# A change to a kernel

A Trainium2 kernel in raw Bass. Each change is traced through the code before it is run; then its result is given, and at the end why.

## The inputs

From the reference program:

~~~python
kernel_name = 'mk_prb_d1_jaxref_r4_d9dd17'
~~~

The reference program's inputs, by name, type and shape:

~~~text
L0_attn_x: float32 [8, 1024, 256]
L0_attn_Wq: float32 [256, 256]
L0_attn_Wk: float32 [128, 256]
L0_attn_Wv: float32 [128, 256]
L0_attn_Wo: float32 [256, 256]
L0_attn_bo: float32 [256]
L0_ffn_weight_q: int8 [256, 256]
L0_ffn_weight_scale: float32 [256]
L0_ffn_bias: float32 [256]
~~~

## The kernel

This version passes the check below. Parts that the changes do not touch are left out, as marked.

~~~python
from contextlib import ExitStack
import numpy as np
import concourse.bass as bass
import concourse.mybir as mybir
from concourse.alu_op_type import AluOpType as ALU
F32 = mybir.dt.float32
BF16 = mybir.dt.bfloat16
I8 = mybir.dt.int8
I32 = mybir.dt.int32
ACT = mybir.ActivationFunctionType
AX_X = mybir.AxisListType.X
P = 128
BATCH, SEQ, EMBED = 8, 1024, 256
HEADS, KV_HEADS, HEAD_DIM = 16, 8, 16
GROUP = HEADS // KV_HEADS
TOKENS = BATCH * SEQ
TILES = TOKENS // P
UNITS = BATCH * KV_HEADS
BLOCKS = SEQ // P
HALF = SEQ // 2
EC = EMBED // P
PARTS = 3
QK_CHUNKS = 3
PAIRS = ((3, 0, 0, 0, 1), (2, 1, 0, 0, 1), (1, 2, 0, 0, 0))
SPLIT_ROWS = sum(p[0] for p in PAIRS) * HEAD_DIM
ALIBI_ROWS = 3 * BLOCKS
ROW_K = SPLIT_ROWS + ALIBI_ROWS
MAX_ROWS = 2
COL_K = ROW_K + MAX_ROWS
# ... lines 30 to 32 left out
Q_MAX = 127.0
# ... lines 34 to 39 stand in the diff
PBUFS = 4
SLOTS = 2 * BLOCKS
ROW_SET = 3 + 1 + GROUP * 3 + 1
COL_SET = ROW_SET + GROUP * MAX_ROWS
def alibi_rows():
    tok = np.arange(SEQ)
    block, inside = tok // P, tok % P
# ... lines 47 to 53 stand in the diff
    dist = -abs(np.arange(P)[:, None] - np.arange(P)[None, :]).astype(np.float64)
# ... lines 55 to 57 left out
def build(nc, x, wqk_t, wv_t, wo_t, w8_t, w_scale, bias_attn, bias_lin, q_alibi, k_alibi, diag,
          eye, parts_dram, out):
    ctx = ExitStack()
    with ctx:
        def sb(name, shape, dt=F32):
            return ctx.enter_context(nc.sbuf_tensor(name, shape, dt))
        def sem(name):
            return ctx.enter_context(nc.semaphore(name))
        wqk = sb("wqk", [P, EC, QK_CHUNKS * P])
        wv = sb("wv", [P, EC, P])
        wo = sb("wo", [P, EC, EMBED])
        w8_words = sb("w8_words", [P, EC, EMBED // 4], I32)
        w8 = sb("w8", [P, EC, EMBED], BF16)
        wscale = sb("wscale", [P, EMBED])
        bias = sb("bias", [P, EMBED])
        bias2 = sb("bias2", [P, EMBED])
        eye_f = sb("eye_f", [P, P])
        eye_b = sb("eye_b", [P, P], BF16)
        half_pow = sb("half_pow", [P, 1])
        base = sb("base", [P, RING, EMBED])
# ... lines 78 to 80 left out
        xn = sb("xn", [P, 2, EMBED])
# ... lines 82 to 95 stand in the diff
        d_row = sb("d_row", [P, 2, GROUP * P], BF16)
        k_col = sb("k_col", [P, 2, SEQ], BF16)
        q_col = sb("q_col", [P, 2, GROUP, SEQ], BF16)
# ... lines 99 to 101 left out
        neg_max = sb("neg_max", [P, 2, MAX_ROWS * BLOCKS], BF16)
        neg_max_t = sb("neg_max_t", [MAX_ROWS * BLOCKS, 2, P], BF16)
        probs = sb("probs", [P, PBUFS, GROUP, SEQ])
# ... lines 105 to 121 stand in the diff
        xn_ready = sem("xn_ready")
        xscale_ready = sem("xscale_ready")
        xq_ready = sem("xq_ready")
        xn_turned = sem("xn_turned")
        xn_t_ready = sem("xn_t_ready")
        qkv_made = sem("qkv_made")
# ... lines 128 to 134 stand in the diff
        lin_made = sem("lin_made")
        lin_scaled = sem("lin_scaled")
        base_ready = sem("base_ready")
# ... lines 138 to 140 left out
        row_scores = sem("row_scores")
# ... lines 142 to 144 left out
        max_t_ready = sem("max_t_ready")
# ... lines 146 to 151 left out
        att_normed = sem("att_normed")
        att_tile_ready = sem("att_tile_ready")
        att_turned = sem("att_turned")
        att_t_ready = sem("att_t_ready")
# ... lines 156 to 162 stand in the diff
            eng.wait_ge(s, value)
        def wait_apart(eng, s, value):
            if isinstance(value, int) and value <= 0:
                return
            if not isinstance(value, int):
                eng.wait_ge(consts_loaded, CONSTS)
            eng.wait_ge(s, value)
# ... lines 170 to 178 left out
        def run_units(eng, unit):
            for first, end, prep, prev, proj, row_heads, row_set in SEGMENTS:
                flags = dict(prep=prep, prev=prev, proj=proj, row_heads=row_heads, row_set=row_set)
                if end - first == 1:
                    unit(first, first % 2, flags)
                else:
                    assert (end - first) % 2 == 0
# ... lines 186 to 202 stand in the diff
        @block.sync
        def _(sp):
            def load_x(t):
                sp.dma_start(base[:, bass.ds(t % RING, 1), :].rearrange("p a d -> p (a d)"),
# ... lines 207 to 213 stand in the diff
            def load_set(u, k_dst, q_dst, d_dst, k_rows, done):
                g, tok = u % KV_HEADS, (u // KV_HEADS) * SEQ
# ... lines 216 to 239 left out
            def place_max(u, par, e):
                wait_apart(sp, max_t_ready, GROUP * u + e + 1)
                for m in range(MAX_ROWS):
                    sp.dma_start(q_col[ROW_K + m:ROW_K + m + 1, par, e, :].rearrange(
# ... lines 244 to 306 stand in the diff
        def _(pool):
# ... lines 308 to 310 left out
            pool.wait_ge(consts_loaded, CONSTS)
# ... lines 312 to 314 left out
            def find_rstd(t, par):
                wait_apart(pool, stats_ready, 2 * (t + 1))
                wait_apart(pool, xn_ready, t - 1)
                pool.tensor_scalar(rstd[:, par, 0:1], mean_var[:, par, 1:2], LN_EPS, 1.0, ALU.add,
                                   ALU.mult).then_inc(rstd_ready, 1)
# ... lines 320 to 392 stand in the diff
                dve.bn_aggr(mean_var[:, par, :], stats[:, par, :]).then_inc(stats_ready, 1)
            def normalise(t, par):
                dve.wait_ge(stats_ready, 2 * t + 2)
                dve.wait_ge(rstd_ready, 2 * (t + 1))
                wait(dve, xq_ready, 3 * (t - 1))
                wait(dve, xn_turned, t - 1)
                dve.tensor_scalar(xn[:, par, :], x_at(t), mean_var[:, par, 0:1], rstd[:, par, 1:2],
                                  ALU.subtract, ALU.mult).then_inc(xn_ready, 1)
            def find_scale(t, par):
                dve.wait_ge(xn_ready, t + 1)
                wait(dve, lin_scaled, t - 1)
                dve.tensor_reduce(amax[:, par, :], xn[:, par, :], AX_X, ALU.max,
                                  apply_absolute_value=True).then_inc(xscale_ready, 1)
                dve.wait_ge(xscale_ready, 3 * t + 1)
                dve.tensor_scalar(xscale[:, par, :], amax[:, par, :], Q_EPS, 1.0 / Q_MAX, ALU.max,
# ... lines 408 to 424 stand in the diff
                    wait(dve, max_split, 2 * (n - 1))
                dve.tensor_reduce(row_max[:, e, qb:qb + 1], ps_row[qb % 2][:, :], AX_X,
                                  ALU.max).then_inc(row_max_found, 1)
            def split_max(n, e):
                dve.wait_ge(row_max_found, BLOCKS * (n + 1))
                wait(dve, max_turned, n - 1)
                dve.tensor_scalar(neg_max[:, e, 0:BLOCKS], row_max[:, e, :], -1.0, None,
                                  ALU.mult).then_inc(max_split, 1)
                dve.wait_ge(max_split, 2 * n + 1)
                dve.scalar_tensor_tensor(out=neg_max[:, e, BLOCKS:2 * BLOCKS], in0=row_max[:, e, :],
# ... lines 435 to 443 stand in the diff
                turned = ps_work[:, :].rearrange("p (s e h c) -> p e h s c", s=4, e=GROUP, h=2)
                dve.reciprocal(rsum[:, :, :],
                               ps_work[:, :].rearrange("p (s j c) -> p s j c", s=4, j=4)[
                                   :, :, :, HEAD_DIM:HEAD_DIM + 1].rearrange(
                                       "p s j c -> p s (j c)")).then_inc(rsum_ready, 1)
                dve.wait_ge(rsum_ready, u + 1)
                for e in range(GROUP):
                    dst = att[:, bass.ds(u // KV_HEADS % 2 * BLOCKS, BLOCKS),
                              bass.ds(u % KV_HEADS * GROUP * HEAD_DIM + e * HEAD_DIM, HEAD_DIM)]
                    sums = rsum[:, :, 2 * e:2 * e + 2].rearrange("p s h -> p h s").unsqueeze(3)
                    dve.tensor_tensor(dst.rearrange("p (h s) c -> p h s c", h=2),
# ... lines 455 to 466 stand in the diff
                for s in range(SLOTS):
                    if s < BLOCKS and f["row_heads"] >= 1:
                        reduce_block(GROUP * u + 3, 1, s)
# ... lines 470 to 533 stand in the diff
                    wait(act, pv_done, BLOCKS * u + c - PBUFS + 1)
                for h in range(2):
                    act.wait_ge(col_scores, 2 * SLOTS * u + 2 * s + h + 1)
                    act.activation(probs[:, c % PBUFS, e, h * HALF:(h + 1) * HALF], ps_col[h][:, :],
                                   ACT.Exp, scale=SCALE).then_inc(exp_done, 1)
            def keep_pv(u):
# ... lines 540 to 549 stand in the diff
                for s in range(SLOTS):
# ... lines 551 to 615 stand in the diff
                q = q_row[0:ROW_K, par, e, qb * P:(qb + 1) * P]
                for h in range(2):
                    here = ps_row[qb % 2][:, h * HALF:(h + 1) * HALF]
                    mm = pe.matmul(here, q, k_row[0:ROW_K, par, h * HALF:(h + 1) * HALF], start=True,
                                   stop=(h != diag_half))
                    if h == diag_half:
                        mm = pe.matmul(here[:, diag_at:diag_at + P], eye_b[:, :],
                                       d_row[:, par, e * P:(e + 1) * P], start=False, stop=True)
# ... lines 624 to 643 stand in the diff
                k = k_col[0:COL_K, par, c * P:(c + 1) * P]
                for h in range(2):
                    wait(pe, exp_done, 2 * SLOTS * u + 2 * s + h - 1)
# ... lines 647 to 652 left out
            def pv_block(u, par, c):
# ... lines 654 to 661 left out
                mm.then_inc(pv_done, 1)
            def turn_pv(u):
                pe.wait_ge(pv_copied, u + 1)
                for s in range(4):
# ... lines 666 to 685 stand in the diff
                    col_block(u, par, s)
                    if s < BLOCKS and f["row_heads"] >= 1:
                        row_block(GROUP * u + 3, 1 - par, 1, s)
                    if s >= BLOCKS and f["row_heads"] >= 2:
                        if s == BLOCKS:
                            wait_row_set(u + 2, par)
                        row_block(GROUP * u + 4, par, 0, s - BLOCKS)
                    if s == 1 and f["prev"]:
# ... lines 694 to 750 stand in the diff
# ... lines 751 to 771 left out
    parts_dram = nc.dram_tensor("parts_dram", (QK_CHUNKS * P, PARTS, TOKENS), BF16).ap()
# ... lines 773 to 776 left out
~~~

## The check

Each version is built for the chip and then run in the instruction-level simulator with its race detector on. The run must end, and the outputs must be finite and agree with the reference within bounds. A version can fail by a data race, a semaphore race, a deadlock, NaN or inf, wrong values, a read of memory that it has not written, or a refusal by the build. The simulator fills memory that was never written with NaN and refuses most reads of bytes that still belong to an earlier tile.

## Change 1, to the kernel above

~~~diff
--- before.py
+++ after.py
@@ -34,6 +34,8 @@
 ROUND = 12582912.0
 SCALE = HEAD_DIM ** -0.5
 PREP_AHEAD = 11
+FIRST_TILES = 9
+BULK_TILES = 8
 OUT_BEHIND = 9
 RING = 32
 ATT_RING = 16
@@ -47,7 +49,7 @@
     onehot = (block[None, :] == np.arange(BLOCKS)[:, None]).astype(np.float64)
     far = np.arange(BLOCKS)[:, None] - block[None, :]
     q = np.stack([2.0 ** -(1 + e) * np.concatenate([onehot, onehot, onehot * inside])
-                  for e in range(GROUP)])
+                  for e in range(GROUP)], 1)
     one = np.concatenate([-float(P) * abs(far), np.sign(far) * inside[None, :], -np.sign(far) * 1.0])
     k = np.stack([np.concatenate([4.0 ** -g * one, np.ones((MAX_ROWS, SEQ))])
                   for g in range(KV_HEADS)])
@@ -82,14 +84,14 @@
         amax = sb("amax", [P, 2, 1])
         xscale = sb("xscale", [P, 2, 1])
         xinv = sb("xinv", [P, 2, 1])
+        xclip = sb("xclip", [P, EMBED])
         xround = sb("xround", [P, EMBED])
-        xint = sb("xint", [P, EMBED])
         xq = sb("xq", [P, 2, EMBED], BF16)
         xn_t = sb("xn_t", [P, EC, P])
         xq_t = sb("xq_t", [P, EC, P], BF16)
-        rest = sb("rest", [P, QK_CHUNKS * P])
+        rest = sb("rest", [P, 2, QK_CHUNKS * P])
         parts = sb("parts", [P, 2, PARTS, QK_CHUNKS * P], BF16)
-        lin = sb("lin", [P, EMBED])
+        lin = sb("lin", [P, 2, EMBED])
         v_all = sb("v_all", [P, RING, P])
         k_row = sb("k_row", [P, 2, SEQ], BF16)
         q_row = sb("q_row", [P, 2, GROUP, SEQ], BF16)
@@ -105,17 +107,20 @@
         pv_out = sb("pv_out", [P, HALF])
         rsum = sb("rsum", [P, 4, 4])
         att = sb("att", [P, ATT_RING, EMBED])
-        att_tile = sb("att_tile", [P, EMBED])
-        att_t = sb("att_t", [P, EC, P])
+        att_tile = sb("att_tile", [P, 2, EMBED])
+        att_t = sb("att_t", [P, 2, EC, P])
         out_tile = sb("out_tile", [P, 2, EMBED])
         ps_row = [ctx.enter_context(nc.psum_tensor(f"ps_row{i}", [P, SEQ], F32)) for i in range(2)]
         ps_col = [ctx.enter_context(nc.psum_tensor(f"ps_col{i}", [P, HALF], F32)) for i in range(2)]
         ps_pv = ctx.enter_context(nc.psum_tensor("ps_pv", [P, HALF], F32))
         ps_work = ctx.enter_context(nc.psum_tensor("ps_work", [P, HALF], F32))
-        work_b = ps_work[:, :].bitcast(BF16)
+        early = [(ps_row[i][:, 0:HALF], ps_row[i][:, HALF:SEQ]) for i in range(2)]
+        work = (ps_work[:, :], ps_work[:, :])
         consts_loaded = sem("consts_loaded")
+        alibi_loaded = sem("alibi_loaded")
         consts_made = sem("consts_made")
         w8_ready = sem("w8_ready")
+        first_x_loaded = [sem(f"first_x_loaded{i}") for i in range(2)]
         x_loaded = sem("x_loaded")
         stats_ready = sem("stats_ready")
         rstd_ready = sem("rstd_ready")
@@ -128,7 +133,8 @@
         v_kept = sem("v_kept")
         high_ready = sem("high_ready")
         rest_ready = sem("rest_ready")
-        parts_ready = sem("parts_ready")
+        middle_ready = sem("middle_ready")
+        low_ready = sem("low_ready")
         parts_stored = sem("parts_stored")
         xq_turned = sem("xq_turned")
         xq_t_ready = sem("xq_t_ready")
@@ -156,7 +162,8 @@
         projected = sem("projected")
         out_ready = sem("out_ready")
         out_stored = [sem(f"out_stored{i}") for i in range(2)]
-        CONSTS = 16 * 16
+        CONSTS = 16 * 8
+        ALIBI = 16 * 2
         def wait(eng, s, value):
             if isinstance(value, int) and value <= 0:
                 return
@@ -186,17 +193,12 @@
                     with eng.Fori(first, end - 1, 2) as u0:
                         for j in range(2):
                             unit(u0 + j, (first + j) % 2, flags)
-        def prepare_first(eng, prepare):
-            prepare(0, 0)
-            with eng.Fori(1, PREP_AHEAD - 1, 2) as t0:
+        def staggered(eng, first, end, step):
+            step(first, None, first % 2)
+            with eng.Fori(first + 1, end - 1, 2) as t0:
                 for j in range(2):
-                    prepare(t0 + j, (1 + j) % 2)
-        def project_last(eng, project):
-            first = UNITS - OUT_BEHIND
-            with eng.Fori(first, TILES - 1, 2) as t0:
-                for j in range(2):
-                    project(t0 + j, (first + j) % 2)
-            project(TILES - 1, (TILES - 1) % 2)
+                    step(t0 + j, t0 + j - 1, (first + 1 + j) % 2)
+            step(None, end - 1, end % 2)
         def bank_half(block):
             return block // (BLOCKS // 2), (block % (BLOCKS // 2)) * P
         block = ctx.enter_context(nc.Block())
@@ -207,7 +209,7 @@
                              x[bass.ds(t * P, P), :]).then_inc(x_loaded, 16)
             def store_parts(t, par):
                 wait_apart(sp, parts_stored, 16 * QK_CHUNKS * t)
-                wait_apart(sp, parts_ready, 2 * (t + 1))
+                wait_apart(sp, low_ready, t + 1)
                 for c in range(QK_CHUNKS):
                     sp.dma_start(parts_dram[c * P:(c + 1) * P, :, bass.ds(t * P, P)],
                                  parts[:, par, :, c * P:(c + 1) * P]).then_inc(parts_stored, 16)
@@ -244,63 +246,74 @@
                         "p (a r) -> p a r", a=BLOCKS),
                         neg_max_t[m * BLOCKS:(m + 1) * BLOCKS, e, :]).then_inc(
                             col_set_loaded[par], 16)
-            for dst, src in ((wqk, wqk_t), (wv, wv_t), (wo, wo_t), (w8_words, w8_t)):
+            sp.dma_start(base[:, 0, :], x[0:P, :]).then_inc(first_x_loaded[0], 16)
+            sp.dma_start(eye_f[:, :], eye).then_inc(consts_loaded, 16)
+            sp.dma_start(base[:, 1:BULK_TILES, :],
+                         x[P:BULK_TILES * P, :].rearrange("(t p) d -> p t d", p=P)).then_inc(
+                             first_x_loaded[1], 16)
+            for dst, src in ((wqk, wqk_t), (wv, wv_t), (w8_words, w8_t), (wo, wo_t)):
                 sp.dma_start(dst[:, :, :], src.rearrange("(c p) n -> p c n", p=P)).then_inc(
                     consts_loaded, 16)
             for dst, src in ((wscale, w_scale), (bias, bias_attn), (bias2, bias_lin)):
                 sp.dma_start(dst[:, :], src.unsqueeze(0).broadcast_to([P, EMBED])).then_inc(
                     consts_loaded, 16)
-            sp.dma_start(eye_f[:, :], eye).then_inc(consts_loaded, 16)
-            for s in range(2):
-                for e in range(GROUP):
-                    for dst in (q_row, q_col):
-                        sp.dma_start(dst[SPLIT_ROWS:ROW_K, s, e, :], q_alibi[e]).then_inc(
-                            consts_loaded, 16)
-            load_x(0)
-            def prepare(t, par):
-                wait_apart(sp, x_loaded, 16 * (t + 1))
-                load_x(t + 1)
-                store_parts(t, par)
-            prepare_first(sp, prepare)
-            wait_apart(sp, parts_stored, 16 * QK_CHUNKS * PREP_AHEAD)
+            load_x(BULK_TILES)
+            for dst in (q_row, q_col):
+                sp.dma_start(dst[SPLIT_ROWS:ROW_K, :, :, :].rearrange("r s e n -> r s (e n)"),
+                             q_alibi.rearrange("r e n -> r (e n)").unsqueeze(1).broadcast_to(
+                                 [ALIBI_ROWS, 2, GROUP * SEQ])).then_inc(alibi_loaded, 16)
+            def next_x(t):
+                wait_apart(sp, x_loaded, 16 * (t - BULK_TILES))
+                load_x(t)
+            store_parts(0, 0)
+            with sp.Fori(1, BULK_TILES - 2, 2) as t0:
+                for j in range(2):
+                    store_parts(t0 + j, (1 + j) % 2)
+            store_parts(BULK_TILES - 1, (BULK_TILES - 1) % 2)
+            sp.wait_ge(parts_stored, 16 * QK_CHUNKS * BULK_TILES)
             load_row_set(0, 0)
+            next_x(9)
+            store_parts(8, 0)
             load_row_set(1, 1)
             load_col_set(0, 0)
+            next_x(10)
+            store_parts(9, 1)
             place_max(0, 0, 0)
+            store_parts(10, 0)
             place_max(0, 0, 1)
-            wait_apart(sp, row_scores, GROUP * BLOCKS)
+            sp.wait_ge(row_scores, GROUP * BLOCKS)
             load_row_set(2, 0)
             def unit(u, par, f):
                 if f["prep"]:
                     if f["proj"]:
                         wait_apart(sp, out_ready, u - OUT_BEHIND)
-                    wait_apart(sp, x_loaded, 16 * (u + PREP_AHEAD))
-                    if not (isinstance(u, int) and u == 0):
-                        load_x(u + PREP_AHEAD)
+                    next_x(u + PREP_AHEAD)
                 not_last = not (isinstance(u, int) and u == UNITS - 1)
                 if not_last:
                     wait_apart(sp, col_scores, 2 * SLOTS * u)
                     load_col_set(u + 1, 1 - par)
                     place_max(u + 1, 1 - par, 0)
-                if f["prep"]:
-                    store_parts(u + PREP_AHEAD, (par + PREP_AHEAD) % 2)
+                if f["proj"]:
+                    store_out(u - OUT_BEHIND, (par + OUT_BEHIND) % 2)
                 if not_last:
                     place_max(u + 1, 1 - par, 1)
                 if f["row_set"]:
                     wait_apart(sp, row_scores, BLOCKS * GROUP * (u + 2))
-                    if f["prep"]:
-                        wait_apart(sp, parts_stored, 16 * QK_CHUNKS * (u + PREP_AHEAD))
-                    else:
-                        wait_apart(sp, parts_stored, 16 * QK_CHUNKS * TILES)
+                    wait_apart(sp, parts_stored,
+                               16 * QK_CHUNKS * (u + PREP_AHEAD if f["prep"] else TILES))
                     load_row_set(u + 3, 1 - par)
-                if f["proj"]:
-                    store_out(u - OUT_BEHIND, (par + OUT_BEHIND) % 2)
+                if f["prep"]:
+                    store_parts(u + PREP_AHEAD, (par + PREP_AHEAD) % 2)
             def store_out(t, par):
                 wait_apart(sp, out_ready, t + 1)
                 sp.dma_start(out[bass.ds(t * P, P), :], out_tile[:, par, :]).then_inc(
                     out_stored[par], 16)
             run_units(sp, unit)
-            project_last(sp, store_out)
+            first = TILES - OUT_BEHIND
+            with sp.Fori(first, TILES - 2, 2) as t0:
+                for j in range(2):
+                    store_out(t0 + j, (first + j) % 2)
+            store_out(TILES - 1, (TILES - 1) % 2)
             for s in out_stored:
                 wait_apart(sp, s, 16 * TILES // 2)
         @block.gpsimd
@@ -320,73 +333,69 @@
                 wait_apart(pool, rstd_ready, 2 * t + 1)
                 pool.tensor_tensor(rstd[:, par, 1:2], rstd[:, par, 0:1], half_pow[:, :],
                                    ALU.pow).then_inc(rstd_ready, 1)
-            def quantise(t, par):
-                wait_apart(pool, xscale_ready, 3 * (t + 1))
-                wait_apart(pool, xq_ready, 3 * t)
-                pool.tensor_scalar(xround[:, :], xn[:, par, :], xinv[:, par, :], ROUND, ALU.mult,
-                                   ALU.add).then_inc(xq_ready, 1)
-                wait_apart(pool, xq_ready, 3 * t + 1)
-                pool.tensor_scalar(xint[:, :], xround[:, :], -ROUND, 1.0, ALU.add,
-                                   ALU.mult).then_inc(xq_ready, 1)
-                wait_apart(pool, xq_ready, 3 * t + 2)
-                wait_apart(pool, xq_turned, t - 1)
-                pool.tensor_scalar(xq[:, par, :], xint[:, :], Q_MAX, -Q_MAX - 1, ALU.min,
-                                   ALU.max).then_inc(xq_ready, 1)
-            def split_rest(t, par):
-                wait_apart(pool, rest_ready, t + 1)
-                wait_apart(pool, parts_stored, 16 * QK_CHUNKS * (t - 1))
-                pool.tensor_copy(parts[:, par, 1, :], rest[:, :]).then_inc(parts_ready, 1)
-                wait_apart(pool, parts_ready, 2 * t + 1)
-                pool.tensor_tensor(parts[:, par, 2, :], rest[:, :], parts[:, par, 1, :],
-                                   ALU.subtract).then_inc(parts_ready, 1)
-            def add_linear(t):
+            def find_low(t, par):
+                wait_apart(pool, middle_ready, t + 1)
+                pool.tensor_tensor(parts[:, par, 2, :], rest[:, par, :], parts[:, par, 1, :],
+                                   ALU.subtract).then_inc(low_ready, 1)
+            def add_linear(t, par):
+                here = base[:, bass.ds(t % RING, 1), :].rearrange("p a d -> p (a d)")
                 wait_apart(pool, lin_scaled, t + 1)
-                here = base[:, bass.ds(t % RING, 1), :].rearrange("p a d -> p (a d)")
-                pool.tensor_tensor(lin[:, :], lin[:, :], wscale[:, :], ALU.mult).then_inc(
-                    base_ready, 1)
                 pool.tensor_tensor(here, here, bias[:, :], ALU.add).then_inc(base_ready, 1)
-                wait_apart(pool, base_ready, 3 * t + 2)
-                pool.tensor_tensor(here, here, lin[:, :], ALU.add).then_inc(base_ready, 1)
+                wait_apart(pool, base_ready, 2 * t + 1)
+                pool.tensor_tensor(here, here, lin[:, par, :], ALU.add).then_inc(base_ready, 1)
             def gather_v(u, par):
                 wait_apart(pool, pv_done, BLOCKS * (u - 1))
                 src = v_all[:, bass.ds((u // KV_HEADS) % (RING // BLOCKS) * BLOCKS, BLOCKS),
                             bass.ds(u % KV_HEADS * HEAD_DIM, HEAD_DIM)]
                 pool.tensor_copy(v_unit[:, par, :, 0:HEAD_DIM], src).then_inc(v_unit_ready, 1)
-            def take_att(t):
-                wait_apart(pool, att_turned, t)
-                pool.tensor_copy(att_tile[:, :], att[:, bass.ds(t % ATT_RING, 1), :].rearrange(
+            def take_att(t, par):
+                wait_apart(pool, att_turned, t - 1)
+                pool.tensor_copy(att_tile[:, par, :], att[:, bass.ds(t % ATT_RING, 1), :].rearrange(
                     "p a d -> p (a d)")).then_inc(att_tile_ready, 1)
-            def prepare(t, par):
-                find_rstd(t, par)
-                quantise(t, par)
-                split_rest(t, par)
-                add_linear(t)
-            prepare_first(pool, prepare)
-            wait_apart(pool, v_kept, BLOCKS)
+            find_rstd(0, 0)
+            find_rstd(1, 1)
+            def first_step(new, old, par):
+                if new is not None and not (isinstance(new, int) and new + 1 < 2):
+                    find_rstd(new + 1, 1 - par)
+                if old is not None:
+                    find_low(old, 1 - par)
+                    add_linear(old, 1 - par)
+            staggered(pool, 0, FIRST_TILES, first_step)
+            for t in range(FIRST_TILES, PREP_AHEAD):
+                if t > FIRST_TILES:
+                    find_rstd(t, t % 2)
+                find_low(t, t % 2)
+                add_linear(t, t % 2)
             gather_v(0, 0)
             def unit(u, par, f):
+                t, tpar = u + PREP_AHEAD, (par + PREP_AHEAD) % 2
+                if f["proj"]:
+                    wait_apart(pool, att_normed, GROUP * (u - 1))
+                    take_att(u - OUT_BEHIND, (par + OUT_BEHIND) % 2)
                 if not (isinstance(u, int) and u == UNITS - 1):
                     wait_apart(pool, v_kept, u + PREP_AHEAD if f["prep"] else TILES)
                     gather_v(u + 1, 1 - par)
-                if f["proj"]:
-                    wait_apart(pool, att_normed, GROUP * (u - 1))
-                    take_att(u - OUT_BEHIND)
                 if f["prep"]:
-                    prepare(u + PREP_AHEAD, (par + PREP_AHEAD) % 2)
+                    find_rstd(t, tpar)
+                    find_low(t, tpar)
+                    add_linear(t, tpar)
             run_units(pool, unit)
-            def last(t, par):
-                wait_apart(pool, att_normed, GROUP * UNITS)
-                take_att(t)
-            project_last(pool, last)
+            def last_step(new, old, par):
+                if new is not None:
+                    wait_apart(pool, att_normed, GROUP * UNITS)
+                    take_att(new, par)
+            staggered(pool, TILES - OUT_BEHIND, TILES, last_step)
         @block.vector
         def _(dve):
-            dve.wait_ge(consts_loaded, CONSTS)
-            dve.tensor_copy(w8[:, :, :], w8_words[:, :, :].bitcast(I8)).then_inc(w8_ready, 1)
-            dve.tensor_copy(eye_b[:, :], eye_f[:, :]).then_inc(w8_ready, 1)
             def x_at(t):
                 return base[:, bass.ds(t % RING, 1), :].rearrange("p a d -> p (a d)")
             def find_stats(t, par):
-                dve.wait_ge(x_loaded, 16 * (t + 1))
+                if isinstance(t, int) and t < BULK_TILES:
+                    dve.wait_ge(first_x_loaded[min(t, 1)], 16)
+                elif t is not None and not isinstance(t, int) or t >= BULK_TILES:
+                    wait(dve, x_loaded, 16 * (t - BULK_TILES + 1))
+                stats_of(t, par)
+            def stats_of(t, par):
                 wait(dve, rstd_ready, 2 * (t - 1))
                 dve.bn_stats(stats[:, par, :], x_at(t)).then_inc(stats_ready, 1)
                 wait_apart(dve, stats_ready, 2 * t + 1)
@@ -408,17 +417,51 @@
                                   ALU.mult).then_inc(xscale_ready, 1)
                 dve.wait_ge(xscale_ready, 3 * t + 2)
                 dve.reciprocal(xinv[:, par, :], xscale[:, par, :]).then_inc(xscale_ready, 1)
-            def find_rest(t, par):
+            def quantise(t, par):
+                dve.wait_ge(xscale_ready, 3 * (t + 1))
+                wait(dve, xq_ready, 3 * t)
+                dve.tensor_scalar(xclip[:, :], xn[:, par, :], xinv[:, par, :], Q_MAX, ALU.mult,
+                                  ALU.min).then_inc(xq_ready, 1)
+                dve.wait_ge(xq_ready, 3 * t + 1)
+                dve.tensor_scalar(xround[:, :], xclip[:, :], -Q_MAX - 1, ROUND, ALU.max,
+                                  ALU.add).then_inc(xq_ready, 1)
+                dve.wait_ge(xq_ready, 3 * t + 2)
+                wait(dve, xq_turned, t - 1)
+                dve.tensor_scalar(xq[:, par, :], xround[:, :], -ROUND, None,
+                                  ALU.add).then_inc(xq_ready, 1)
+            def find_rest(t, par, bank):
                 dve.wait_ge(high_ready, t + 1)
-                wait(dve, parts_ready, 2 * t)
-                dve.tensor_tensor(rest[:, :], ps_work[:, 0:QK_CHUNKS * P], parts[:, par, 0, :],
+                wait(dve, low_ready, t - 1)
+                dve.tensor_tensor(rest[:, par, :], bank[:, 0:QK_CHUNKS * P], parts[:, par, 0, :],
                                   ALU.subtract).then_inc(rest_ready, 1)
-            def prepare(t, par):
-                find_stats(t, par)
-                normalise(t, par)
-                find_scale(t, par)
-                find_rest(t, par)
-            prepare_first(dve, prepare)
+                dve.wait_ge(rest_ready, t + 1)
+                dve.tensor_copy(parts[:, par, 1, :], rest[:, par, :]).then_inc(middle_ready, 1)
+            def scale_lin(t, par, bank):
+                dve.wait_ge(lin_made, t + 1)
+                wait(dve, base_ready, 2 * (t - 1))
+                dve.scalar_tensor_tensor(out=lin[:, par, :], in0=bank[:, 0:EMBED],
+                                         scalar=xscale[:, par, :], in1=wscale[:, :], op0=ALU.mult,
+                                         op1=ALU.mult).then_inc(lin_scaled, 1)
+            find_stats(0, 0)
+            dve.wait_ge(first_x_loaded[1], 16)
+            stats_of(1, 1)
+            dve.wait_ge(consts_loaded, CONSTS)
+            dve.tensor_copy(eye_b[:, :], eye_f[:, :]).then_inc(w8_ready, 1)
+            dve.tensor_copy(w8[:, :, :], w8_words[:, :, :].bitcast(I8)).then_inc(w8_ready, 1)
+            dve.wait_ge(x_loaded, 2 * 16)
+            def first_step(new, old, par):
+                if new is not None:
+                    normalise(new, par)
+                    if not (isinstance(new, int) and new == 0):
+                        stats_of(new + 1, 1 - par)
+                if old is not None:
+                    find_rest(old, 1 - par, early[1 - par][1])
+                if new is not None:
+                    find_scale(new, par)
+                    quantise(new, par)
+                if old is not None:
+                    scale_lin(old, 1 - par, early[1 - par][0])
+            staggered(dve, 0, FIRST_TILES, first_step)
             def reduce_block(n, e, qb):
                 dve.wait_ge(row_scores, BLOCKS * n + qb + 1)
                 if qb == 0:
@@ -435,9 +478,21 @@
                                          scalar=-1.0, in1=neg_max[:, e, 0:BLOCKS], op0=ALU.mult,
                                          op1=ALU.subtract).then_inc(max_split, 1)
             for n in range(3):
+                t = FIRST_TILES + n
                 for qb in range(BLOCKS):
                     reduce_block(n, n % 2, qb)
+                    if t < PREP_AHEAD:
+                        if qb == 0 and n > 0:
+                            find_stats(t, t % 2)
+                        if qb == 1:
+                            normalise(t, t % 2)
+                            find_scale(t, t % 2)
+                            quantise(t, t % 2)
+                        if qb == 5:
+                            find_rest(t, t % 2, work[1])
                 split_max(n, n % 2)
+                if t < PREP_AHEAD:
+                    scale_lin(t, t % 2, work[0])
             def norm(u):
                 dve.wait_ge(pv_turned, u + 1)
                 wait(dve, att_normed, GROUP * u)
@@ -455,12 +510,12 @@
                                       turned[:, e, :, :, 0:HEAD_DIM],
                                       sums.broadcast_to([P, 2, 4, HEAD_DIM]),
                                       ALU.mult).then_inc(att_normed, 1)
-            def finish(t, par):
+            def finish(t, par, bank):
                 dve.wait_ge(projected, t + 1)
-                dve.wait_ge(base_ready, 3 * (t + 1))
+                dve.wait_ge(base_ready, 2 * (t + 1))
                 stored = (t - par) // 2
                 wait(dve, out_stored[par], 16 * stored)
-                dve.tensor_tensor(out_tile[:, par, :], ps_work[:, 0:EMBED], x_at(t),
+                dve.tensor_tensor(out_tile[:, par, :], bank[:, 0:EMBED], x_at(t),
                                   ALU.add).then_inc(out_ready, 1)
             def unit(u, par, f):
                 t, tpar = u + PREP_AHEAD, (par + PREP_AHEAD) % 2
@@ -470,64 +525,72 @@
                     if s >= BLOCKS and f["row_heads"] >= 2:
                         reduce_block(GROUP * u + 4, 0, s - BLOCKS)
                     if s == 2 and f["prep"]:
-                        find_stats(t, tpar)
-                    if s == 3 and f["prep"]:
+                        wait(dve, x_loaded, 16 * (t - BULK_TILES + 1))
+                        stats_of(t, tpar)
+                    if s == 3 and f["prev"]:
+                        norm(u - 1)
+                    if s == 4 and f["prep"]:
                         normalise(t, tpar)
-                    if s == 4 and f["prev"]:
-                        norm(u - 1)
                     if s == 5 and f["prep"]:
                         find_scale(t, tpar)
-                    if s == 7 and f["prep"]:
-                        find_rest(t, tpar)
+                    if s == 6 and f["prep"]:
+                        quantise(t, tpar)
                     if s == 7 and f["row_heads"] >= 1:
                         split_max(GROUP * u + 3, 1)
+                    if s == 7 and f["proj"]:
+                        finish(u - OUT_BEHIND, (par + OUT_BEHIND) % 2, work[1])
+                    if s == 11 and f["prep"]:
+                        find_rest(t, tpar, work[1])
                     if s == 15 and f["row_heads"] >= 2:
                         split_max(GROUP * u + 4, 0)
-                    if s == 15 and f["proj"]:
-                        finish(u - OUT_BEHIND, (par + OUT_BEHIND) % 2)
+                    if s == 15 and f["prep"]:
+                        scale_lin(t, tpar, work[0])
             run_units(dve, unit)
             norm(UNITS - 1)
-            project_last(dve, finish)
+            def last_step(new, old, par):
+                if old is not None:
+                    finish(old, 1 - par, early[1 - par][1])
+            staggered(dve, TILES - OUT_BEHIND, TILES, last_step)
         @block.scalar
         def _(act):
-            def keep_xn_t(t):
+            def keep_xn_t(t, bank):
                 act.wait_ge(xn_turned, t + 1)
                 wait(act, qkv_made, t)
-                act.activation(xn_t[:, :, :].rearrange("p c n -> p (c n)"), ps_work[:, 0:EMBED],
+                act.activation(xn_t[:, :, :].rearrange("p c n -> p (c n)"), bank[:, 0:EMBED],
                                ACT.Copy).then_inc(xn_t_ready, 1)
-            def keep_qkv(t, par):
+            def keep_qkv(t, par, bank):
                 act.wait_ge(qkv_made, t + 1)
                 act.activation(v_all[:, bass.ds(t % RING, 1), :].rearrange("p a d -> p (a d)"),
-                               ps_work[:, QK_CHUNKS * P:], ACT.Copy).then_inc(v_kept, 1)
+                               bank[:, QK_CHUNKS * P:], ACT.Copy).then_inc(v_kept, 1)
                 wait(act, parts_stored, 16 * QK_CHUNKS * (t - 1))
-                act.activation(parts[:, par, 0, :], ps_work[:, 0:QK_CHUNKS * P],
+                act.activation(parts[:, par, 0, :], bank[:, 0:QK_CHUNKS * P],
                                ACT.Copy).then_inc(high_ready, 1)
-            def keep_xq_t(t):
+            def keep_xq_t(t, bank):
                 act.wait_ge(xq_turned, t + 1)
                 wait(act, lin_made, t)
-                act.activation(xq_t[:, :, :].rearrange("p c n -> p (c n)"), work_b[:, 0:EMBED],
-                               ACT.Copy).then_inc(xq_t_ready, 1)
-            def keep_lin(t, par):
-                act.wait_ge(lin_made, t + 1)
-                act.wait_ge(xscale_ready, 3 * t + 2)
-                wait(act, base_ready, 3 * t)
-                act.activation(lin[:, :], ps_work[:, 0:EMBED], ACT.Copy,
-                               scale=xscale[:, par, :]).then_inc(lin_scaled, 1)
-            def prepare(t, par):
-                keep_xn_t(t)
-                keep_qkv(t, par)
-                keep_xq_t(t)
-                keep_lin(t, par)
-            prepare_first(act, prepare)
+                act.activation(xq_t[:, :, :].rearrange("p c n -> p (c n)"),
+                               bank.bitcast(BF16)[:, 0:EMBED], ACT.Copy).then_inc(xq_t_ready, 1)
+            def first_step(new, old, par):
+                if new is not None:
+                    keep_xn_t(new, early[par][0])
+                if old is not None:
+                    keep_xq_t(old, early[1 - par][0])
+                if new is not None:
+                    keep_qkv(new, par, early[par][1])
+            staggered(act, 0, FIRST_TILES, first_step)
             def keep_max_t(u, par, e):
                 act.wait_ge(max_turned, GROUP * u + e + 1)
                 if not (isinstance(u, int) and u == 0):
                     act.wait_ge(col_set_loaded[1 - par],
                                 16 * COL_SET * ((u - 1 - (1 - par)) // 2 + 1))
-                act.activation(neg_max_t[:, e, :], work_b[0:MAX_ROWS * BLOCKS, 0:P],
-                               ACT.Copy).then_inc(max_t_ready, 1)
-            keep_max_t(0, 0, 0)
-            keep_max_t(0, 0, 1)
+                act.activation(neg_max_t[:, e, :], work[0].bitcast(BF16)[
+                    0:MAX_ROWS * BLOCKS, 0:P], ACT.Copy).then_inc(max_t_ready, 1)
+            for n in range(2):
+                t = FIRST_TILES + n
+                keep_xn_t(t, work[0])
+                keep_qkv(t, t % 2, work[1])
+                keep_xq_t(t, work[0])
+                keep_max_t(0, 0, n)
             def exps(u, s):
                 c, e = s // GROUP, s % GROUP
                 if e == 0:
@@ -540,10 +603,10 @@
                 act.wait_ge(pv_done, BLOCKS * (u + 1))
                 wait(act, pv_turned, u)
                 act.activation(pv_out[:, :], ps_pv[:, :], ACT.Copy).then_inc(pv_copied, 1)
-            def keep_att_t(t):
+            def keep_att_t(t, par, bank):
                 act.wait_ge(att_turned, t + 1)
-                wait(act, projected, t)
-                act.activation(att_t[:, :, :].rearrange("p c n -> p (c n)"), ps_work[:, 0:EMBED],
+                wait(act, projected, t - 1)
+                act.activation(att_t[:, par, :, :].rearrange("p c n -> p (c n)"), bank[:, 0:EMBED],
                                ACT.Copy).then_inc(att_t_ready, 1)
             def unit(u, par, f):
                 t, tpar = u + PREP_AHEAD, (par + PREP_AHEAD) % 2
@@ -551,65 +614,70 @@
                     if s == 2 and f["prev"]:
                         keep_pv(u - 1)
                     exps(u, s)
-                    if s == 1 and not (isinstance(u, int) and u == UNITS - 1):
+                    if s == 0 and not (isinstance(u, int) and u == UNITS - 1):
                         keep_max_t(u + 1, 1 - par, 0)
-                    if s == 5 and f["prep"]:
-                        keep_xn_t(t)
-                    if s == 6 and f["prep"]:
-                        keep_qkv(t, tpar)
+                    if s == 4 and f["proj"]:
+                        keep_att_t(u - OUT_BEHIND, (par + OUT_BEHIND) % 2, work[0])
                     if s == 8 and f["prep"]:
-                        keep_xq_t(t)
+                        keep_xn_t(t, work[0])
                     if s == 9 and f["row_heads"] >= 1:
                         keep_max_t(u + 1, 1 - par, 1)
                     if s == 10 and f["prep"]:
-                        keep_lin(t, tpar)
-                    if s == 12 and f["proj"]:
-                        keep_att_t(u - OUT_BEHIND)
+                        keep_qkv(t, tpar, work[1])
+                    if s == 12 and f["prep"]:
+                        keep_xq_t(t, work[0])
             run_units(act, unit)
             keep_pv(UNITS - 1)
-            project_last(act, lambda t, par: keep_att_t(t))
+            def last_step(new, old, par):
+                if new is not None:
+                    keep_att_t(new, par, early[par][0])
+            staggered(act, TILES - OUT_BEHIND, TILES, last_step)
         @block.tensor
         def _(pe):
-            def turn_xn(t, par):
+            def turn_xn(t, par, bank):
                 pe.wait_ge(xn_ready, t + 1)
                 for c in range(EC):
-                    mm = pe.transpose(ps_work[:, c * P:(c + 1) * P], xn[:, par, c * P:(c + 1) * P],
+                    mm = pe.transpose(bank[:, c * P:(c + 1) * P], xn[:, par, c * P:(c + 1) * P],
                                       eye_f[:, :])
                 mm.then_inc(xn_turned, 1)
-            def make_qkv(t):
+            def make_qkv(t, bank):
                 pe.wait_ge(xn_t_ready, t + 1)
                 for m in range(QK_CHUNKS):
                     for c in range(EC):
-                        pe.matmul(ps_work[:, m * P:(m + 1) * P], wqk[:, c, m * P:(m + 1) * P],
+                        pe.matmul(bank[:, m * P:(m + 1) * P], wqk[:, c, m * P:(m + 1) * P],
                                   xn_t[:, c, :], start=(c == 0), stop=(c == EC - 1))
                 for c in range(EC):
-                    mm = pe.matmul(ps_work[:, QK_CHUNKS * P:], xn_t[:, c, :], wv[:, c, :],
+                    mm = pe.matmul(bank[:, QK_CHUNKS * P:], xn_t[:, c, :], wv[:, c, :],
                                    start=(c == 0), stop=(c == EC - 1))
                 mm.then_inc(qkv_made, 1)
-            def turn_xq(t, par):
+            def turn_xq(t, par, bank):
                 pe.wait_ge(xq_ready, 3 * (t + 1))
                 for c in range(EC):
-                    mm = pe.transpose(work_b[:, c * P:(c + 1) * P], xq[:, par, c * P:(c + 1) * P],
-                                      eye_b[:, :])
+                    mm = pe.transpose(bank.bitcast(BF16)[:, c * P:(c + 1) * P],
+                                      xq[:, par, c * P:(c + 1) * P], eye_b[:, :])
                 mm.then_inc(xq_turned, 1)
-            def make_lin(t):
+            def make_lin(t, bank):
                 pe.wait_ge(xq_t_ready, t + 1)
                 for c in range(EC):
-                    mm = pe.matmul(ps_work[:, 0:EMBED], xq_t[:, c, :], w8[:, c, :], start=(c == 0),
+                    mm = pe.matmul(bank[:, 0:EMBED], xq_t[:, c, :], w8[:, c, :], start=(c == 0),
                                    stop=(c == EC - 1))
                 mm.then_inc(lin_made, 1)
             def free_after_max(n):
                 wait(pe, max_t_ready, n)
             pe.wait_ge(consts_loaded, CONSTS)
             pe.wait_ge(w8_ready, 2)
-            def prepare(t, par):
-                wait(pe, lin_scaled, t)
-                turn_xn(t, par)
-                make_qkv(t)
-                pe.wait_ge(rest_ready, t + 1)
-                turn_xq(t, par)
-                make_lin(t)
-            prepare_first(pe, prepare)
+            def first_step(new, old, par):
+                if new is not None:
+                    wait(pe, lin_scaled, new - 1)
+                    turn_xn(new, par, early[par][0])
+                if old is not None:
+                    turn_xq(old, 1 - par, early[1 - par][0])
+                if new is not None:
+                    wait(pe, rest_ready, new - 1)
+                    make_qkv(new, early[par][1])
+                if old is not None:
+                    make_lin(old, early[1 - par][0])
+            staggered(pe, 0, FIRST_TILES, first_step)
             def row_block(n, par, e, qb):
                 wait(pe, row_max_found, BLOCKS * n + qb - 1)
                 diag_half, diag_at = bank_half(qb)
@@ -624,20 +692,34 @@
                 mm.then_inc(row_scores, 1)
             def turn_max(n, e):
                 pe.wait_ge(max_split, 2 * (n + 1))
-                pe.transpose(work_b[0:MAX_ROWS * BLOCKS, 0:P], neg_max[:, e, :],
+                pe.transpose(work[0].bitcast(BF16)[0:MAX_ROWS * BLOCKS, 0:P], neg_max[:, e, :],
                              eye_b[:, :]).then_inc(max_turned, 1)
             def wait_row_set(u, par):
                 pe.wait_ge(row_set_loaded[par], 16 * ROW_SET * ((u - par) // 2 + 1))
-            pe.wait_ge(lin_scaled, PREP_AHEAD)
+            pe.wait_ge(lin_scaled, FIRST_TILES)
+            pe.wait_ge(rest_ready, FIRST_TILES)
+            pe.wait_ge(alibi_loaded, ALIBI)
             wait_row_set(0, 0)
             for n in range(3):
+                t = FIRST_TILES + n
                 if n == 2:
                     wait_row_set(1, 1)
                 for qb in range(BLOCKS):
                     row_block(n, n // 2, n % 2, qb)
-                if n < 2:
-                    free_after_max(n)
-                    turn_max(n, n % 2)
+                    if qb == 0 and n > 0:
+                        pe.wait_ge(lin_scaled, t)
+                        turn_max(n - 1, (n - 1) % 2)
+                    if t < PREP_AHEAD:
+                        if qb == 3:
+                            free_after_max(n)
+                            turn_xn(t, t % 2, work[0])
+                        if qb == 4:
+                            make_qkv(t, work[1])
+                        if qb == 6:
+                            pe.wait_ge(rest_ready, t + 1)
+                            turn_xq(t, t % 2, work[0])
+                        if qb == 7:
+                            make_lin(t, work[0])
             def col_block(u, par, s):
                 c, e = s // GROUP, s % GROUP
                 diag_half, diag_at = bank_half(c)
@@ -666,20 +748,21 @@
                     mm = pe.transpose(ps_work[:, s * P:(s + 1) * P], pv_out[:, s * P:(s + 1) * P],
                                       eye_f[:, :])
                 mm.then_inc(pv_turned, 1)
-            def turn_att(t):
+            def turn_att(t, par, bank):
                 pe.wait_ge(att_tile_ready, t + 1)
                 for c in range(EC):
-                    mm = pe.transpose(ps_work[:, c * P:(c + 1) * P], att_tile[:, c * P:(c + 1) * P],
+                    mm = pe.transpose(bank[:, c * P:(c + 1) * P], att_tile[:, par, c * P:(c + 1) * P],
                                       eye_f[:, :])
                 mm.then_inc(att_turned, 1)
-            def project(t):
+            def project(t, par, bank):
                 pe.wait_ge(att_t_ready, t + 1)
                 for c in range(EC):
-                    mm = pe.matmul(ps_work[:, 0:EMBED], att_t[:, c, :], wo[:, c, :], start=(c == 0),
-                                   stop=(c == EC - 1))
+                    mm = pe.matmul(bank[:, 0:EMBED], att_t[:, par, c, :], wo[:, c, :],
+                                   start=(c == 0), stop=(c == EC - 1))
                 mm.then_inc(projected, 1)
             def unit(u, par, f):
                 t, tpar = u + PREP_AHEAD, (par + PREP_AHEAD) % 2
+                before = u - OUT_BEHIND, (par + OUT_BEHIND) % 2
                 for s in range(SLOTS):
                     if s == 0:
                         pe.wait_ge(col_set_loaded[par], 16 * COL_SET * ((u - par) // 2 + 1))
@@ -694,57 +777,52 @@
                         pv_block(u - 1, 1 - par, BLOCKS - 1)
                     if s >= 3 and s % 2:
                         pv_block(u, par, (s - 3) // 2)
-                    if s == 1 and not (isinstance(u, int) and u == UNITS - 1):
-                        if f["proj"]:
-                            wait(pe, out_ready, u - OUT_BEHIND)
-                        elif f["prep"]:
-                            pe.wait_ge(lin_scaled, u + PREP_AHEAD)
+                    if s == 0 and not (isinstance(u, int) and u == UNITS - 1):
+                        pe.wait_ge(lin_scaled, u + PREP_AHEAD if f["prep"] else TILES)
                         free_after_max(GROUP * u + 2)
                         turn_max(GROUP * u + 2, 0)
-                    if s == 3 and f["prev"]:
-                        wait(pe, out_ready, u - OUT_BEHIND if f["proj"] else 0)
+                    if s == 2 and f["prev"]:
                         free_after_max(GROUP * u + 3 if not (isinstance(u, int) and u == UNITS - 1)
                                        else GROUP * u + 2)
                         turn_pv(u - 1)
-                    if s == 5 and f["prep"]:
-                        free_after_max(GROUP * u + 3)
-                        if f["prev"]:
+                    if s == 4 and f["proj"]:
+                        pe.wait_ge(att_normed, GROUP * u)
+                        turn_att(*before, work[0])
+                    if s == 6 and f["proj"]:
+                        project(*before, work[1])
+                    if s == 8 and f["prep"]:
+                        if f["proj"]:
+                            pe.wait_ge(out_ready, u - OUT_BEHIND + 1)
+                        elif f["prev"]:
                             pe.wait_ge(att_normed, GROUP * u)
-                        turn_xn(t, tpar)
-                    if s == 6 and f["prep"]:
-                        make_qkv(t)
-                    if s == 8 and f["prep"]:
-                        pe.wait_ge(rest_ready, t + 1)
-                        turn_xq(t, tpar)
+                        else:
+                            free_after_max(GROUP * u + 3)
+                        turn_xn(t, tpar, work[0])
                     if s == 9 and f["row_heads"] >= 1:
                         if f["prep"]:
-                            pe.wait_ge(xq_t_ready, t + 1)
-                        elif f["prev"]:
-                            pe.wait_ge(att_normed, GROUP * u)
+                            pe.wait_ge(xn_t_ready, t + 1)
+                        else:
+                            pe.wait_ge(out_ready, u - OUT_BEHIND + 1)
                         turn_max(GROUP * u + 3, 1)
                     if s == 10 and f["prep"]:
                         free_after_max(GROUP * u + 4)
-                        make_lin(t)
-                    if s == 12 and f["proj"]:
-                        if f["prep"]:
-                            pe.wait_ge(lin_scaled, t + 1)
-                        elif f["row_heads"] >= 1:
-                            free_after_max(GROUP * u + 4)
-                        else:
-                            pe.wait_ge(att_normed, GROUP * u)
-                        turn_att(u - OUT_BEHIND)
-                    if s == 14 and f["proj"]:
-                        project(u - OUT_BEHIND)
+                        make_qkv(t, work[1])
+                    if s == 12 and f["prep"]:
+                        pe.wait_ge(rest_ready, t + 1)
+                        turn_xq(t, tpar, work[0])
+                    if s == 14 and f["prep"]:
+                        make_lin(t, work[0])
             run_units(pe, unit)
             pv_block(UNITS - 1, (UNITS - 1) % 2, BLOCKS - 1)
             pe.wait_ge(out_ready, UNITS - OUT_BEHIND)
             turn_pv(UNITS - 1)
-            pe.wait_ge(att_normed, GROUP * UNITS)
-            def last(t, par):
-                pe.wait_ge(out_ready, t)
-                turn_att(t)
-                project(t)
-            project_last(pe, last)
+            def last_step(new, old, par):
+                if new is not None:
+                    turn_att(new, par, early[par][0])
+                if old is not None:
+                    wait(pe, out_ready, old - 1)
+                    project(old, 1 - par, early[1 - par][1])
+            staggered(pe, TILES - OUT_BEHIND, TILES, last_step)
 def kernel(**inputs):
     import concourse.bacc as bacc
     from concourse.bass_utils import run_bass_kernel_spmd
~~~

### Trace

1. Hunks in order.
- Constants FIRST_TILES=9, BULK_TILES=8.
- `alibi_rows`: q stacked on axis 1, so (24, 2, 1024).
- SBUF: `xclip` replaces `xint`; `rest`, `lin`, `att_tile`, `att_t` gain a dimension of 2.
- PSUM: `early[i]` names the two banks of `ps_row[i]`; `work` names the `ps_work` bank twice.
- Semaphores: `alibi_loaded`, `first_x_loaded[0..1]`, `middle_ready`, `low_ready`. CONSTS=128, ALIBI=32.
- `staggered` replaces `prepare_first` and `project_last`.
- SP: new start-up loads, bulk load of x, `next_x`, unrolled first stores, reordered unit.
- Pool: quantise, the middle part and the scale product leave; `find_low`, `add_linear`, `take_att` are re-indexed.
- DVE: takes `quantise`, the middle part and `scale_lin`; has a new prologue and staggered loops, and new work between row blocks.
- ACT and PE: take bank arguments, staggered loops and new slot positions.

2. Constant counts. On `consts_loaded` SP issues eye_f (1), four weight loads (4), and three broadcasts (3): 8 DMAs, 128, equal to `16 * 8`. On `alibi_loaded` there are two, for q_row and q_col: 32. Each is waited at its full total. The Trainium skill's DMA page says only the full 16 per DMA means that all data landed, and these totals meet that.

3. Shape of the alibi load. Source "r e n" becomes [24, 2048], then unsqueezed and broadcast to [24, 2, 2048]. Destination rows 96 to 120 of [P, 2, 2, 1024] become [24, 2, 2048]. They agree. The DRAM declaration of q_alibi is left out and is not guessed at.

4. Loop bounds of `staggered(0, 9)`. step(0, None, 0); Fori(1, 8, 2) gives t0 = 1, 3, 5, 7, so new = 1..8 with old = 0..7; then step(None, 8, 1), which uses 1 - par = 0 for tile 8. With 55 to 64: step 55, Fori(56, 63, 2) covers 56..63, then old = 63 with par 0, so its slot is 1. Parities agree.

5. SP's stores: store_parts(0), Fori(1, 6, 2) gives 1..6, then 7. Tiles 0..7 are stored. Afterwards `next_x(9)`, store 8, `next_x(10)`, stores 9 and 10. All eleven are there.

6. x loads as SP issues them. Tile 0 goes on `first_x_loaded[0]`; tiles 1..7 (`base[:, 1:BULK_TILES, :]`) on `first_x_loaded[1]`; `load_x(BULK_TILES)` is tile 8 and adds 16 to `x_loaded`. Tile 9 comes from `next_x(9)`: wait `16 * (9 - 8)` = 16, then a load, bringing the count to 32. Tile 10 waits for 32 and brings it to 48. In unit 0, `next_x(11)` waits for 48. The arithmetic is consistent with one load in flight.

7. Who needs which tile in the DVE prologue? `find_stats(0, 0)` waits on first_x_loaded[0]. Then `dve.wait_ge(first_x_loaded[1], 16)` and `stats_of(1, 1)`. In `first_step` every new from 1 to 8 calls `stats_of(new + 1, 1 - par)`, so tiles 2..9 are read with no wait inside. The one cover for tiles 8 and 9 is `dve.wait_ge(x_loaded, 2 * 16)`, placed before `staggered(dve, 0, FIRST_TILES, first_step)`.

8. Can `x_loaded` reach 32 at that place? After `load_x(BULK_TILES)` it is 16. The other 16 need `next_x(9)`, which SP reaches only after `store_parts(0, 0)` through `store_parts(7, 1)`, `sp.wait_ge(parts_stored, 16 * QK_CHUNKS * BULK_TILES)` = 384, and `load_row_set(0, 0)`. `def next_x(t)` before the stores only defines a function. So SP sits in `store_parts(0, 0)` at `wait_apart(sp, low_ready, t + 1)`, value 1. `wait_apart` skips only values of 0 or less, so this wait is issued.

9. Who raises `low_ready` to 1? Only Pool's `find_low(0, 0)`, which first waits for `middle_ready` 1. `middle_ready` is raised only by DVE's `find_rest`, whose first call is in step(1, 0, 1) of the staggered loop, after DVE's wait for 32. The circle is: DVE waits x_loaded 32, SP must issue tile 9, SP waits low_ready 1, Pool waits middle_ready 1, DVE is behind its own wait. Nothing breaks it.

10. Could another printed line raise `x_loaded`? The increments are inside `load_x`, and its printed callers are `load_x(BULK_TILES)` and `next_x`. ACT, PE and Pool code as printed issues none. Parts of SP's helpers (216 to 239) are left out; they stand inside load_set and the loaders after it, all called after the first stores at the earliest.

11. The other engines at that moment. Pool has done find_rstd(0) and (1), since stats_ready reaches 4; in its step for new = 1 it wants `find_rstd(2)`, stats_ready 6, which DVE has not made. PE has consts and w8_ready 2, then waits for xn_ready 1. ACT waits for xn_turned 1. All are blocked, which confirms the stall instead of offering a way out.

12. Does a different failure come before it? Accesses up to the stall include DMA into base slots 0, 1..7 and 8, which are disjoint; bn_stats on tiles 0 and 1 after their own full semaphores; eye_b and w8 copies after CONSTS. `stats_of` has `wait_apart(dve, stats_ready, 2 * t + 1)` between bn_stats and bn_aggr, which the skill's VectorE page makes necessary for a same-engine read after write. Pool's pow waits for rstd_ready 2t+1. None races.

13. Build legality of the new operands. `quantise` uses a [P, 1] fp32 pointer plus an immediate; `scale_lin` has one PSUM tensor input and one SBUF input, so the limit of one PSUM input per VectorE instruction holds. Pool's remaining operations touch SBUF only. The bf16 transposes write unit-step even runs. `find_stats(10, 0)` takes the elif branch and waits for 48, which is legal. No refusal shows.

14. Later places, briefly. PE's `wait(pe, rest_ready, new - 1)` before make_qkv into `early[par][1]` covers tile new - 2 in that bank; `wait(pe, lin_scaled, new - 1)` covers `early[par][0]`. `lin` is reused after base_ready 2(t-1). These look sound, but execution never arrives there.

15. Weighing. The cycle in steps 7 to 9 holds on every schedule, because each link is one engine's program order plus one semaphore with one printed source. Nothing earlier fails. The forecast is a hang in the first tile's preparation, with DVE stopped on x_loaded at 16 of 32.

Verdict before the run: it deadlocks (chance of passing: 3 in 100).

### Result

The version deadlocked.

~~~text
DeadlockException: Deadlock detected!
simulate(): machine quiescent with 43 timeline(s) still parked — deadlock:
  core 0 I-1578: parked on SemWait { wait: SyncWait { sync_type: semaphore, id: 107, ant_name: Some("stats_ready"), wait_mode: sem_ge_reg, wait_value: None, wait_reg: Some("Pool_tmp_1574") }, receive_overhead_ns: 8 }
  core 0 I-2135: parked on SemWait { wait: SyncWait { sync_type: semaphore, id: 106, ant_name: Some("x_loaded"), wait_mode: sem_ge_imm, wait_value: Some(32), wait_reg: None }, receive_overhead_ns: 11 }
  core 0 I-3807: parked on SemWait { wait: SyncWait { sync_type: semaphore, id: 112, ant_name: Some("xn_turned"), wait_mode: sem_ge_imm, wait_value: Some(1), wait_reg: None }, receive_overhead_ns: 8 }
  core 0 I-5456: parked on SemWait { wait: SyncWait { sync_type: semaphore, id: 109, ant_name: Some("xn_ready"), wait_mode: sem_ge_imm, wait_value: Some(1), wait_reg: None }, receive_overhead_ns: 29 }
[cut]
~~~

## Trying a fix

Steps 6 to 9 already found this. I-2135 is DVE's `dve.wait_ge(x_loaded, 2 * 16)`, the 32 in the message; I-1578, I-3807 and I-5456 wait behind it on `stats_ready`, `xn_turned` and `xn_ready`. The printed list is cut. Tile 9 must be loaded before the first store.

~~~diff
--- before.py
+++ after.py
@@ -266,4 +266,5 @@
                 wait_apart(sp, x_loaded, 16 * (t - BULK_TILES))
                 load_x(t)
+            next_x(9)
             store_parts(0, 0)
             with sp.Fori(1, BULK_TILES - 2, 2) as t0:
@@ -273,5 +274,4 @@
             sp.wait_ge(parts_stored, 16 * QK_CHUNKS * BULK_TILES)
             load_row_set(0, 0)
-            next_x(9)
             store_parts(8, 0)
             load_row_set(1, 1)
~~~

SP now waits for tile 8 at 16 and loads tile 9 before any store, so `x_loaded` reaches 32 without DVE. Lowering DVE's wait would not do: `stats_of(9, 1)` precedes `find_rest(7, ...)`, which store 7 needs. The loads stay one at a time, and tile 10 still waits for 32. The remaining risk is a fault in the reordered pipeline or in left-out lines that the early stall hid. Chance of passing: 86 in 100.

The patched version stopped with an error in the simulator.

~~~text
ValueError: sem-ge-reg wait on semaphore #119 (low_ready) compares with register DVE_tmp_2191 = -1, which the hardware reads as unsigned 4294967295. A wait value must be between 0 and 2147483647.
~~~

### A second try, on top of the first

The first fault is gone, and one that it hid now shows. The message gives wait value -1 on `low_ready` in a DVE register. `staggered` passes old = t0 + j - 1 from `Fori(first + 1, ...)`, so its first pass has a register holding tile 0. `find_rest` then waits for `low_ready` at t - 1 = -1; `wait` skips only Python integers, not registers. The change's `t - 1` lines with this loop set it off. `scale_lin` would follow with 2 * (t - 1) = -2 on `base_ready`. Peeling two steps gives tile 0 as an integer and leaves even loops, 3 to 8 and 58 to 63. `take_att` and `keep_att_t` likely have the same slip at u = 9, in a left-out segment; `t - par` is never negative there and never looser than `t - 1`.

~~~diff
--- before.py
+++ after.py
@@ -196,5 +196,7 @@
         def staggered(eng, first, end, step):
             step(first, None, first % 2)
-            with eng.Fori(first + 1, end - 1, 2) as t0:
+            for t in range(first + 1, first + 3):
+                step(t, t - 1, t % 2)
+            with eng.Fori(first + 3, end - 1, 2) as t0:
                 for j in range(2):
                     step(t0 + j, t0 + j - 1, (first + 1 + j) % 2)
@@ -350,5 +352,5 @@
                 pool.tensor_copy(v_unit[:, par, :, 0:HEAD_DIM], src).then_inc(v_unit_ready, 1)
             def take_att(t, par):
-                wait_apart(pool, att_turned, t - 1)
+                wait_apart(pool, att_turned, t - par)
                 pool.tensor_copy(att_tile[:, par, :], att[:, bass.ds(t % ATT_RING, 1), :].rearrange(
                     "p a d -> p (a d)")).then_inc(att_tile_ready, 1)
@@ -606,5 +608,5 @@
             def keep_att_t(t, par, bank):
                 act.wait_ge(att_turned, t + 1)
-                wait(act, projected, t - 1)
+                wait(act, projected, t - par)
                 act.activation(att_t[:, par, :, :].rearrange("p c n -> p (c n)"), bank[:, 0:EMBED],
                                ACT.Copy).then_inc(att_t_ready, 1)
~~~

The loops now start with old = 2, so every register wait in them is positive, and the parity of new = first + 3 equals that of first + 1, so buffers and banks stay right. For even tiles `t - par` waits for the previous turn or projection, which needs nothing that stands behind that wait, so it closes no circle. What remains is a fault in the units or in left-out lines that has not yet been reached. Chance of passing: 84 in 100.

The patched version passed the check.

The patched version passed, not run on a chip. The run confirms peeling: integer tile 0 skips its two waits, and the loops keep the change's overlap. The two `t - par` edits rest on a guess at left-out segments and no run tested them alone; they order more than `t - 1`, giving up double-buffering slack for even tiles. The second try's "The loops now start with old = 2" holds only for the loops from tile 0; those of the last tiles start with old = 57.

## Why change 1 failed

The deciding rule comes from the code: each engine's program order plus an increment that stands behind the wait. In its start-up the old kernel issued `load_x(t + 1)` before `store_parts(t, par)`, so a load there never waited for the current tile's parts. A chip would hang too, since the Trainium skill's hang page names unsatisfiable semaphore waits as a cause (not run).

The second rule is in `wait` and in the simulator's message: only an integer of 0 or less is skipped, while a negative register is read as a huge unsigned count. The old `find_rest` waited for `2 * t`, never negative, and its loop began at tile 1.

The trace in hindsight. The forecast was right. Steps 7 and 8 decided it. Step 9 is false in "Pool waits middle_ready 1": Pool first meets `find_rstd(2)` in its step for new = 1 and is parked on `stats_ready`, 2 × 3 = 6, as step 11 says and the message supports. Step 7's "with no wait inside" holds only for load waits: `stats_of` does wait on `rstd_ready` and `stats_ready`. Step 10 rested on left-out lines 216 to 239. The first result confirms the stall of DVE in steps 7 to 9 and that of ACT and PE in step 11.

Step 14 called the reuse of `lin` after `base_ready` 2(t-1) sound, though step 4 had old = 0 in the loop, where that value is -2. The first try's run stopped on the same slip in `find_rest`. The patched version's pass supports step 13 and the rest of step 14.

To carry over. When a wait for several loads is hoisted to a prologue, count the loads the issuing queue has released by then, and check that no load which the wait counts stands behind a wait that needs work the waiting engine does only later. When a wait value or the tile of a loop's first pass changes, evaluate the value at that pass, where a register may hold tile 0.
